# Early gather of the first two expert slots: a separate DRAM copy of the normalised rows, and a full-row gather afterwards

A Trainium2 kernel in raw Bass, reviewed for correctness before it was run.

## The reference

~~~python
import numpy as np
import jax
import jax.numpy as jnp
def _softmax(x, axis=-1):
    return jax.nn.softmax(x, axis=axis)
def _gelu(x):
    return jax.nn.gelu(x, approximate=True)
def _silu(x):
    return jax.nn.silu(x)
def _sigmoid(x):
    return jax.nn.sigmoid(x)
def _layernorm(x, axis=-1, eps=1e-05):
    m = jnp.mean(x, axis=axis, keepdims=True)
    v = jnp.var(x, axis=axis, keepdims=True)
    return (x - m) / jnp.sqrt(v + eps)
def _scatter_add(tgt, idx, src, axis=0):
    return tgt.at[idx].add(src)
def _segment_sum(src, seg, n):
    return jax.ops.segment_sum(src, seg, n)
kernel_name = 'mk_seq_postln_d1_jaxref_r8_bedf1a'
def setup_inputs(seed: int=0):
    np.random.seed(seed)
    _w = jnp.asarray
    def _L0_attn_setup():
        import jax, jax.numpy as jnp
        import numpy as np
        HIDDEN = 256
        HEADS = 8
        HEAD_DIM = HIDDEN // HEADS
        EPS = 1e-05
        def _position_thetas(head_dim, scale=10000.0):
            x = jnp.linspace(0.0, 1.0, head_dim // 2)
            thetas = 1.0 / scale ** x
            return jnp.repeat(thetas, 2)
        def _decay_gammas(num_heads):
            x = jnp.linspace(np.log(1 / 32), np.log(1 / 64), num_heads)
            return 1.0 - jnp.exp(x)
        def _decay_mask(n, s, gammas):
            qpos = jnp.arange(n, dtype=jnp.float32)[:, None]
            kpos = jnp.arange(s, dtype=jnp.float32)[None, :]
            dist = qpos - kpos
            dist = jnp.where(dist < 0, jnp.inf, dist)
            return gammas[:, None, None] ** dist[None]
        def _multiply_by_i(x):
            xe = x[..., ::2]
            xo = x[..., 1::2]
            return jnp.stack((-xo, xe), axis=-1).reshape(x.shape)
        def _theta_shift(x, sin, cos):
            return x * cos + _multiply_by_i(x) * sin
        key = jax.random.key(seed)
        ks = jax.random.split(key, 10)
        std = 0.02
        x = jax.random.normal(ks[0], (2, 512, HIDDEN), dtype=jnp.float32)
        def lin(k):
            return jax.random.normal(k, (HIDDEN, HIDDEN), dtype=jnp.float32) * std
        return {'x': x, 'w_q': lin(ks[1]), 'b_q': jnp.zeros((HIDDEN,), jnp.float32), 'w_k': lin(ks[2]), 'b_k': jnp.zeros((HIDDEN,), jnp.float32), 'w_v': lin(ks[3]), 'b_v': jnp.zeros((HIDDEN,), jnp.float32), 'w_g': lin(ks[4]), 'b_g': jnp.zeros((HIDDEN,), jnp.float32), 'w_o': lin(ks[5]), 'b_o': jnp.zeros((HIDDEN,), jnp.float32), 'gn_weight': jnp.ones((HIDDEN,), jnp.float32), 'gn_bias': jnp.zeros((HIDDEN,), jnp.float32)}
    _L0_attn_in = _L0_attn_setup()
    def _L0_ffn_setup():
        import jax, jax.numpy as jnp
        import numpy as np
        E, H, I = (8, 256, 512)
        TOP_K = 1
        B, S = (1, 256)
        key = jax.random.key(seed)
        ks = jax.random.split(key, 7)
        std = 0.02
        return {'hidden_states': jax.random.normal(ks[0], (B, S, H), dtype=jnp.float32), 'router_w': jax.random.normal(ks[1], (E, H), dtype=jnp.float32) * std, 'gate_up_proj': jax.random.normal(ks[2], (E, H, 2 * I), dtype=jnp.float32) * std, 'down_proj': jax.random.normal(ks[3], (E, I, H), dtype=jnp.float32) * std, 'shared_gate_w': jax.random.normal(ks[4], (H, I), dtype=jnp.float32) * std, 'shared_up_w': jax.random.normal(ks[5], (H, I), dtype=jnp.float32) * std, 'shared_down_w': jax.random.normal(ks[6], (I, H), dtype=jnp.float32) * std}
    _L0_ffn_in = _L0_ffn_setup()
    _d = {'L0_attn_x': _L0_attn_in['x'], 'L0_attn_w_q': _L0_attn_in['w_q'], 'L0_attn_b_q': _L0_attn_in['b_q'], 'L0_attn_w_k': _L0_attn_in['w_k'], 'L0_attn_b_k': _L0_attn_in['b_k'], 'L0_attn_w_v': _L0_attn_in['w_v'], 'L0_attn_b_v': _L0_attn_in['b_v'], 'L0_attn_w_g': _L0_attn_in['w_g'], 'L0_attn_b_g': _L0_attn_in['b_g'], 'L0_attn_w_o': _L0_attn_in['w_o'], 'L0_attn_b_o': _L0_attn_in['b_o'], 'L0_attn_gn_weight': _L0_attn_in['gn_weight'], 'L0_attn_gn_bias': _L0_attn_in['gn_bias'], 'L0_ffn_router_w': _L0_ffn_in['router_w'], 'L0_ffn_gate_up_proj': _L0_ffn_in['gate_up_proj'], 'L0_ffn_down_proj': _L0_ffn_in['down_proj'], 'L0_ffn_shared_gate_w': _L0_ffn_in['shared_gate_w'], 'L0_ffn_shared_up_w': _L0_ffn_in['shared_up_w'], 'L0_ffn_shared_down_w': _L0_ffn_in['shared_down_w']}
    _x0 = _d['L0_attn_x']
    _d['L0_attn_x'] = jax.random.normal(jax.random.fold_in(jax.random.key(seed), 1), (16, 256, 256), dtype=_x0.dtype)
    del _x0
    return _d
def reference(L0_attn_x, L0_attn_w_q, L0_attn_b_q, L0_attn_w_k, L0_attn_b_k, L0_attn_w_v, L0_attn_b_v, L0_attn_w_g, L0_attn_b_g, L0_attn_w_o, L0_attn_b_o, L0_attn_gn_weight, L0_attn_gn_bias, L0_ffn_router_w, L0_ffn_gate_up_proj, L0_ffn_down_proj, L0_ffn_shared_gate_w, L0_ffn_shared_up_w, L0_ffn_shared_down_w):
    def _L0_attn_ref(x, w_q, b_q, w_k, b_k, w_v, b_v, w_g, b_g, w_o, b_o, gn_weight, gn_bias):
        import jax, jax.numpy as jnp
        import numpy as np
        HIDDEN = 256
        HEADS = 8
        HEAD_DIM = HIDDEN // HEADS
        EPS = 1e-05
        def _position_thetas(head_dim, scale=10000.0):
            x = jnp.linspace(0.0, 1.0, head_dim // 2)
            thetas = 1.0 / scale ** x
            return jnp.repeat(thetas, 2)
        def _decay_gammas(num_heads):
            x = jnp.linspace(np.log(1 / 32), np.log(1 / 64), num_heads)
            return 1.0 - jnp.exp(x)
        def _decay_mask(n, s, gammas):
            qpos = jnp.arange(n, dtype=jnp.float32)[:, None]
            kpos = jnp.arange(s, dtype=jnp.float32)[None, :]
            dist = qpos - kpos
            dist = jnp.where(dist < 0, jnp.inf, dist)
            return gammas[:, None, None] ** dist[None]
        def _multiply_by_i(x):
            xe = x[..., ::2]
            xo = x[..., 1::2]
            return jnp.stack((-xo, xe), axis=-1).reshape(x.shape)
        def _theta_shift(x, sin, cos):
            return x * cos + _multiply_by_i(x) * sin
        B, N, _ = x.shape
        q = x @ w_q + b_q
        k = x @ w_k + b_k
        v = x @ w_v + b_v
        g = x @ w_g + b_g
        def split(t):
            return t.reshape(B, N, HEADS, HEAD_DIM).transpose(0, 2, 1, 3)
        q, k, v = (split(q), split(k), split(v))
        thetas = _position_thetas(HEAD_DIM)
        pos = jnp.arange(N, dtype=jnp.float32)[:, None] * thetas[None, :]
        sin = jnp.sin(pos)[None, None]
        cos = jnp.cos(pos)[None, None]
        q = _theta_shift(q, sin, cos)
        k = _theta_shift(k, sin, cos)
        gammas = _decay_gammas(HEADS)
        mask = _decay_mask(N, N, gammas)
        scale = HEAD_DIM ** 0.5
        sim = jnp.einsum('bhnd,bhsd->bhns', q, k / scale) * mask[None]
        ret = jnp.einsum('bhns,bhsd->bhnd', sim, v)
        ret = ret.transpose(0, 2, 1, 3).reshape(B, N, HIDDEN)
        r = ret.reshape(B, N, HEADS, HEAD_DIM)
        mean = r.mean(axis=-1, keepdims=True)
        var = r.var(axis=-1, keepdims=True)
        r = (r - mean) / jnp.sqrt(var + EPS)
        ret = r.reshape(B, N, HIDDEN) * gn_weight + gn_bias
        gate = jax.nn.silu(g) * ret
        return gate @ w_o + b_o
    def _L0_ffn_ref(hidden_states, router_w, gate_up_proj, down_proj, shared_gate_w, shared_up_w, shared_down_w):
        import jax, jax.numpy as jnp
        import numpy as np
        E, H, I = (8, 256, 512)
        TOP_K = 1
        B, S = (1, 256)
        orig_shape = hidden_states.shape
        x = hidden_states.reshape(-1, H)
        T = x.shape[0]
        logits = x @ router_w.T
        top_vals, top_idx = jax.lax.top_k(logits, TOP_K)
        scores = jnp.full_like(logits, -jnp.inf)
        scores = scores.at[jnp.arange(T)[:, None], top_idx].set(top_vals)
        scores = jax.nn.sigmoid(scores.astype(jnp.float32)).astype(logits.dtype)
        xr = x[None, :, :] * scores.T[:, :, None]
        gate_up = jnp.einsum('eth,ehf->etf', xr, gate_up_proj)
        gate, up = jnp.split(gate_up, 2, axis=-1)
        routed = jnp.einsum('etf,efh->eth', up * jax.nn.silu(gate), down_proj)
        routed_sum = routed.sum(axis=0)
        shared = jax.nn.silu(x @ shared_gate_w) * (x @ shared_up_w) @ shared_down_w
        return (shared + routed_sum).reshape(orig_shape)
    x = L0_attn_x
    x = _layernorm(x + _L0_attn_ref(x, L0_attn_w_q, L0_attn_b_q, L0_attn_w_k, L0_attn_b_k, L0_attn_w_v, L0_attn_b_v, L0_attn_w_g, L0_attn_b_g, L0_attn_w_o, L0_attn_b_o, L0_attn_gn_weight, L0_attn_gn_bias), axis=-1)
    x = _layernorm(x + _L0_ffn_ref(x, L0_ffn_router_w, L0_ffn_gate_up_proj, L0_ffn_down_proj, L0_ffn_shared_gate_w, L0_ffn_shared_up_w, L0_ffn_shared_down_w), axis=-1)
    return x
_drawn_inputs = setup_inputs
def setup_inputs(seed=0):
    import zlib
    import numpy as np
    out = dict(_drawn_inputs(seed))
    spreads = {'L0_attn_b_q': (0.0, 0.409),
     'L0_attn_b_k': (0.0, 0.1),
     'L0_attn_b_v': (0.0, 0.1),
     'L0_attn_b_g': (0.0, 0.441),
     'L0_attn_b_o': (0.0, 0.1),
     'L0_attn_gn_weight': (1.0, 0.6),
     'L0_attn_gn_bias': (0.0, 0.8)}
    factors = {'L0_ffn_router_w': 6.642,
     'L0_ffn_gate_up_proj': 6.261,
     'L0_ffn_down_proj': 6.254,
     'L0_ffn_shared_gate_w': 8.0,
     'L0_ffn_shared_up_w': 8.0,
     'L0_ffn_shared_down_w': 8.0}
    for name, (base, spread) in spreads.items():
        noise = np.random.default_rng([zlib.crc32(name.encode()), seed]).standard_normal(out[name].shape)
        drawn = base * np.exp(spread * noise) if base else spread * noise
        out[name] = jnp.asarray(drawn.astype(out[name].dtype))
    for name, factor in factors.items():
        out[name] = (out[name] * factor).astype(out[name].dtype)
    return out
~~~

## The kernel before

This version passed the check below.

Parts that the change does not touch are left out, as marked.

~~~python
from contextlib import ExitStack
import numpy as np
import concourse.bass as bass
from concourse import mybir
F32 = mybir.dt.float32
F32R = mybir.dt.float32r
I32 = mybir.dt.int32
ALU = mybir.AluOpType
ACT = mybir.ActivationFunctionType
X = mybir.AxisListType.X
P = 128
SEQS, SEQ, D = 16, 256, 256
HEADS = 8
HD = D // HEADS
HALF = HD // 2
PAIRS = SEQS // 2
TOK = 2 * SEQ
TILES = TOK // P
NTILE = SEQS * SEQ // P
KT = D // P
EXPERTS, FF = 8, 512
FT = FF // P
SLOTS = NTILE + EXPERTS - 1
TOKENS = SEQS * SEQ
RING = 4
SEATS = (EXPERTS - 1) * TOKENS + SLOTS * P
SEAT = 3
EPS = 1e-5
N_IN = 13
ROUTE = 13
PASSES = ((0, 0), (0, 1), (1, 0))
def build(nc, x, w_q, b_q, w_k, b_k, w_v, b_v, w_g, b_g, w_o, b_o, gn_w, gn_b, router_w,
          gate_up, down, sh_gate, sh_up, sh_down, rotation, squares, token_seats, free_seats, out):
    ctx = ExitStack()
    with ctx:
        def scratch(name, shape, dt=F32):
            return nc.dram_tensor(name, shape, dt, kind="Internal").ap()
        def f32(ap):
            return ap.bitcast(F32)
        def tensors(stack):
            return lambda name, shape, dt=F32: stack.enter_context(nc.sbuf_tensor(name, shape, dt))
        rot_d = scratch("rot_d", [2, 2, 2, P, TOK])
        xz_d = scratch("xz_d", [TOKENS + 1, 2 * D])
        seat_d = scratch("seat_d", [SEATS, SEAT], I32)
        sb = tensors(ctx)
        ident = sb("ident", [P, P])
        causal = sb("causal", [P, P])
        before = sb("before", [P, P])
        ones = sb("ones", [P, P])
        priority = sb("priority", [P, EXPERTS])
        slot_no = sb("slot_no", [P, SLOTS])
        minus_half = sb("minus_half", [P, TILES * HEADS])
        bias_qk = sb("bias_qk", [P, 2, 2])
        bias_vg = sb("bias_vg", [P, 2 * D])
        bias_o = sb("bias_o", [P, D])
        norm_w = sb("norm_w", [P, D])
        norm_b = sb("norm_b", [P, D])
        wr = sb("wr", [P, 2, KT, EXPERTS], F32R)
        seats = sb("seats", [P, NTILE, SEAT], I32)
        stage = sb("stage", [P, TILES, SEAT], I32)
        place_i = sb("place_i", [P, TILES], I32)
        logits = sb("logits", [P, TILES, EXPERTS])
        top = sb("top", [P, TILES])
        hot = sb("hot", [P, TILES, EXPERTS])
        ranked = sb("ranked", [P, TILES, EXPERTS])
        first_of = sb("first_of", [P, TILES])
        start = sb("start", [P, TILES + 1, EXPERTS])
        spot = sb("spot", [P, TILES, EXPERTS])
        place = sb("place", [P, TILES])
        minus_one = sb("minus_one", [P, TILES])
        inv_e = sb("inv_e", [P, TILES])
        powed = sb("powed", [P, TILES])
        powed1 = sb("powed1", [P, TILES])
        zero = sb("zero", [P, EXPERTS])
        region = sb("region", [P, EXPERTS])
        seat = sb("seat", [P, RING, SEAT], I32)
        half_row = sb("half_row", [P, 2, 2], I32)
        dest = sb("dest", [P, RING], I32)
        places = ExitStack()
        with places:
            p_sb = tensors(places)
            retT = p_sb("retT", [P, 2, TOK])
            y = p_sb("y", [P, TILES, D])
            yT = p_sb("yT", [P, 2, KT, TOK], F32R)
            x_res = p_sb("x_res", [P, TILES, D])
            x1T = p_sb("x1T", [P, 2, KT, TOK], F32R)
            x1 = p_sb("x1", [P, TILES, D])
            wqk = p_sb("wqk", [P, 2, 2, KT, D], F32R)
            wvg = p_sb("wvg", [P, 2, KT, 2 * D], F32R)
            stack = [p_sb("stack_q", [96, HEADS, TOK], F32R),
                     p_sb("stack_k", [96, HEADS, TOK], F32R)]
            prod = p_sb("prod", [P, 2, 4, TOK])
# ... lines 93 to 158 left out
        duo = [ctx.enter_context(nc.psum_tensor(f"duo{i}", [P, 2, 512], F32)) for i in range(4)]
        sim_duo = (duo[1], duo[3], duo[0])
        def new(name):
            return ctx.enter_context(nc.semaphore(name))
        class sig:
# ... lines 164 to 247 left out
            ew_lo2 = new("ew_lo2")
            xsT_ps = new("xsT_ps")
            xsT_hi = new("xsT_hi")
            xsT_lo = new("xsT_lo")
            eg_ps = new("eg_ps")
            e_act_ok = new("e_act_ok")
            eh_ok = new("eh_ok")
            dest_ok = new("dest_ok")
            ehT_ps = new("ehT_ps")
            ehT_ok = new("ehT_ok")
            ed_ps = new("ed_ps")
            sum_ok = new("sum_ok")
            st2_ok = new("st2_ok")
            mv2_ok = new("mv2_ok")
            lne2_ok = new("lne2_ok")
            lnr2_ok = new("lnr2_ok")
            of_ok = new("of_ok")
            seat_in = [new(f"seat_in{i}") for i in range(RING)]
            xz_in = [new(f"xz_in{i}") for i in range(RING)]
            half_row_ok = new("half_row_ok")
            x_only_in = [new(f"x_only_in{i}") for i in range(2)]
            out_done = [new(f"out_done{i}") for i in range(RING)]
        def at(value):
            return max(value, 0) if isinstance(value, int) else value
        def apart(eng):
            eng.sem_inc(sig.apart, 1)
        def has(i):
            return not isinstance(i, int) or 0 <= i < PAIRS
        def is_short(t):
            return isinstance(t, int) and t in (1, PAIRS)
        def x1_of(p):
            return x_res if isinstance(p, int) and p == PAIRS - 1 else x1
        def is_last(t):
            return isinstance(t, int) and t == PAIRS
        def pipeline(eng, step):
            for t in range(3):
                step(t)
            with eng.Fori(3, PAIRS - 1) as t:
                step(t)
            for t in range(PAIRS - 1, PAIRS + 2):
                step(t)
        def slot_pipeline(eng, step):
# ... lines 290 to 296 left out
        def is_slot(s):
            return not isinstance(s, int) or 0 <= s < SLOTS
        def tile_rows(dram, t, q):
            v = dram.rearrange("(t q p) d -> t p q d", q=q, p=P)
            return v[t] if isinstance(t, int) else v[bass.ds(t, 1)].rearrange("a p q d -> (a p) q d")
# ... lines 302 to 305 left out
        def spread(vector, n=D):
            return bass.AP(vector.tensor, 0, [[0, P], [1, n]])
        def over(ap, n):
            return bass.AP(ap.tensor, ap.offset, [list(ap.ap[0]), [0, n], *[list(a) for a in ap.ap[1:]]])
        def each(ap, n):
            return bass.AP(ap.tensor, ap.offset, [*[list(a) for a in ap.ap], [0, n]])
        block = ctx.enter_context(nc.Block())
        @block.sync
        def _(sp):
            sp.dma_start(ident[:, :], squares[:, 0:P]).then_inc(sig.first_in, 16)
            sp.dma_start(x_in[:, :, :], tile_rows(x, 0, TILES)).then_inc(sig.xin, 16)
            sp.dma_start(bias_qk[:, 0, :], b_q.rearrange("(p two) -> p two", two=2)).then_inc(sig.first_in, 16)
            sp.dma_start(bias_qk[:, 1, :], b_k.rearrange("(p two) -> p two", two=2)).then_inc(sig.first_in, 16)
            sp.dma_start(rot[:, :, :], rotation.rearrange("p (f n) -> p f n", f=4)).then_inc(sig.first_in, 16)
            sp.dma_start(causal[:, :], squares[:, P:2 * P]).then_inc(sig.c_in, 16)
# ... lines 321 to 334 left out
            def down_in(first_, after):
                for e in range(first_, after):
                    sp.dma_start(w_dn[:, e, :, :], down[e].rearrange("(k p) n -> p k n", p=P))\
                        .then_inc(sig.edn_in, 16)
            def step(t):
                if has(t + 1):
                    sp.wait_ge(sig.xT_ps, at(t + 1))
                    sp.dma_start(x_in[:, :, :], tile_rows(x, t + 1, TILES)).then_inc(sig.xin, 16)
                if has(t - 1):
                    sp.wait_ge(sig.x1_ok, at(TILES * (t - 1)))
                    sp.dma_start(x_res[:, :, :], tile_rows(x, t - 1, TILES)).then_inc(sig.xres_in, 16)
                if has(t - 2):
                    sp.wait_ge(sig.x1_ok, at(TILES * (t - 1)))
                    sp.dma_start(tile_rows(xz_d[0:TOKENS, 0:D], t - 2, TILES), x1_of(t - 2)[:, :, :])\
                        .then_inc(sig.x1_out, 16)
                if isinstance(t, int) and t == PAIRS:
                    sp.wait_ge(sig.av_ps, 4 * PAIRS)
                    for e in range(EXPERTS):
                        sp.dma_start(w_gu[:, e, :, :], gate_up[e].rearrange("(k p) n -> p k n", p=P))\
                            .then_inc(sig.egu_in[e], 16)
                    sp.wait_ge(sig.o_ps, 2 * PAIRS)
                    down_in(0, 4)
                if isinstance(t, int) and t == PAIRS + 1:
                    sp.wait_ge(sig.x1_out, 16 * PAIRS)
                    sp.wait_ge(sig.zs_ok, 2 * (PAIRS - 1))
                    down_in(7, 8)
                    sp.wait_ge(sig.gu_ps, 2 * FT * PAIRS)
                    down_in(5, 7)
                if has(t):
                    for side in range(2):
                        sp.wait_ge(sig.split_hi, at(4 * t + 2 * side + 2))
                        apart(sp)
                        sp.wait_ge(sig.split_lo, at(4 * t + 2 * side + 2))
                        apart(sp)
                        sp.wait_ge(sig.stack_in, at(192 * t))
                        for part, places in enumerate((slice(1, 3), slice(0, 4, 3))):
                            sp.dma_start(rot_d[side, part].rearrange("e p n -> p e n"), prod[:, side, places, :])\
                                .then_inc(sig.rot_out[side], 16)
                    for side in range(2):
# ... lines 374 to 384 left out
            def sums_out(p):
                sp.wait_ge(sig.zs_ok, at(2 * (p + 1)))
                sp.dma_start(tile_rows(xz_d[0:TOKENS, D:2 * D], p, TILES), zs[:, :, :]).then_inc(sig.zs_out, 16)
            pipeline(sp, step)
            def seat_load(s, r, u):
                if is_slot(s):
                    sp.wait_ge(sig.eh_ok, at(s - RING + 1))
                    apart(sp)
                    sp.wait_ge(sig.dest_ok, at(s - RING + 1))
                    apart(sp)
                    row = sp.value_load(slot_ri[0:1, one(s)], min_val=0, max_val=SEATS - P)
                    sp.dma_start(seat[:, r, :], seat_d[bass.ds(row, P), :]).then_inc(sig.seat_in[r], 16)
            def slot_step(s, r, u):
                seat_load(s + 3, *ahead(r, u, 3))
            sp.wait_ge(sig.plan_ok, 2)
            sp.wait_ge(sig.scat, 16 * NTILE)
            seat_load(0, 0, 0)
            seat_load(1, 1, 0)
            seat_load(2, 2, 0)
            sums_out(PAIRS - 1)
            sp.wait_ge(sig.x1_out, 16 * PAIRS)
            down_in(4, 5)
            slot_pipeline(sp, slot_step)
            for r in range(RING):
                sp.wait_ge(sig.out_done[r], 16 * ((SLOTS - r + RING - 1) // RING))
        @block.scalar
        def _(act):
            def k_rows(w):
                return w.rearrange("(k p) n -> p k n", p=P)
            act.dma_start(raw_qk[:, 0, :, :], k_rows(w_q)).then_inc(sig.wqk_in, 16)
            act.dma_start(raw_qk[:, 1, :, :], k_rows(w_k)).then_inc(sig.wqk_in, 16)
            act.dma_start(raw_vg[:, :, 0:D], k_rows(w_v)).then_inc(sig.wvg_in, 16)
            act.dma_start(raw_vg[:, :, D:2 * D], k_rows(w_g)).then_inc(sig.wvg_in, 16)
            act.dma_start(raw_o[:, :, :], k_rows(w_o)).then_inc(sig.raw_in, 16)
            act.dma_start(raw_gu[:, 0, :, :], k_rows(sh_gate)).then_inc(sig.raw_in, 16)
            act.dma_start(raw_gu[:, 1, :, :], k_rows(sh_up)).then_inc(sig.raw_in, 16)
# ... lines 421 to 436 left out
            def step(t):
# ... lines 438 to 467 left out
                if isinstance(t, int) and t == PAIRS + 1:
                    act.wait_ge(sig.o_ps, 2 * PAIRS)
                    expert_hi(4)
                if has(t) and not (isinstance(t, int) and t == 0):
# ... lines 472 to 500 left out
                if is_last(t):
                    act.wait_ge(sig.av_ps, 4 * PAIRS)
                    for e in range(4):
                        expert_hi(e)
# ... lines 505 to 525 left out
            pipeline(act, step)
            act.wait_ge(sig.gu_ps, 2 * FT * PAIRS)
            expert_hi(5)
            expert_hi(6)
            act.wait_ge(sig.dn_ps, 2 * PAIRS)
            for k in range(KT):
                act.wait_ge(sig.egu_in[EXPERTS - 1], 16)
                nc.scalar.activation(w_gu_hi[:, EXPERTS - 1, k, :], w_gu[:, EXPERTS - 1, k, :], ACT.Copy)\
                    .then_inc(sig.ew_hi, 1)
            def rows_hi(s):
                if is_slot(s):
                    act.wait_ge(sig.xsT_ps, at(s + 1))
                    act.wait_ge(sig.eg_ps, at(2 * s))
                    nc.scalar.activation(xsT[:, 0, :, :], duo[3][:, 0, 0:D].rearrange("p (k n) -> p k n", k=KT),
                                         ACT.Copy).then_inc(sig.xsT_hi, 1)
            def slot_step(s, r, u):
                if is_slot(s):
                    act.wait_ge(sig.eg_ps, at(2 * s + 1))
                    act.wait_ge(sig.eh_ok, at(s))
                    nc.scalar.activation(e_act[:, :], duo[r % 2][:, 0, :], ACT.Silu, scale=f32(seat[:, r, :])[:, 2:3])\
                        .then_inc(sig.e_act_ok, 1)
                rows_hi(s + 1)
                if is_slot(s):
                    act.wait_ge(sig.ehT_ps, at(s + 1))
                    act.wait_ge(sig.ed_ps, at(s))
                    nc.scalar.activation(ehT[:, :, :], duo[2][:, 0, :].rearrange("p (f n) -> p f n", f=FT), ACT.Copy)\
                        .then_inc(sig.ehT_ok, 1)
            rows_hi(0)
            slot_pipeline(act, slot_step)
        @block.gpsimd
        def _(pool):
            nc.gpsimd.memset(minus_half[:, :], -0.5).then_inc(sig.zero_ok, 1)
            nc.gpsimd.memset(minus_one[:, :], -1.0).then_inc(sig.zero_ok, 1)
            nc.gpsimd.memset(inv_e[:, :], float(np.exp(-1.0))).then_inc(sig.zero_ok, 1)
            nc.gpsimd.memset(y[0:1, 0:2, :], 0.0).then_inc(sig.zero_ok, 1)
            pool.wait_ge(sig.zero_ok, 4)
            pool.dma_start(xz_d[TOKENS:TOKENS + 1, :], y[0:1, 0:2, :].rearrange("p q d -> p (q d)"))\
                .then_inc(sig.zrow_out, 16)
            pool.wait_ge(sig.c_in, at(16 * N_IN))
            def step(t):
                if has(t):
                    for side in range(2):
                        pool.wait_ge(sig.prod_ok, at(4 * t + 2 * side + 2))
                        nc.gpsimd.tensor_tensor(prod[:, side, 0, :], prod[:, side, 0, :], prod[:, side, 1, :],
                                                ALU.subtract).then_inc(sig.turned_ok, 1)
                        nc.gpsimd.tensor_tensor(prod[:, side, 3, :], prod[:, side, 3, :], prod[:, side, 2, :],
                                                ALU.add).then_inc(sig.turned_ok, 1)
                if has(t - 1):
                    p = t - 1
                    pool.wait_ge(sig.var_ok, at(2 * p + 2))
                    apart(pool)
                    nc.gpsimd.tensor_scalar(var_e[:, :], var[:, :], EPS, None, ALU.add).then_inc(sig.eps_ok, 1)
                    pool.wait_ge(sig.eps_ok, at(p + 1))
                    pool.wait_ge(sig.rn_ok, at(2 * p))
                    for i in range(2):
                        half = slice(16 * i, 16 * i + 16)
                        nc.gpsimd.tensor_tensor(rstd[:, half], var_e[:, half], minus_half[:, half], ALU.pow)\
                            .then_inc(sig.rstd_ok, 1)
                    if not is_short(t):
                        for i in range(2):
                            two = y[:, 2 * i:2 * i + 2, :]
                            pool.wait_ge(sig.rn_ok, at(2 * p + i + 1))
                            nc.gpsimd.tensor_tensor(two, two, over(norm_w[:, :], 2), ALU.mult).then_inc(sig.y_w, 1)
                            pool.wait_ge(sig.y_w, at(2 * p + i + 1))
                            nc.gpsimd.tensor_tensor(two, two, over(norm_b[:, :], 2), ALU.add).then_inc(sig.y_b, 1)
                            pool.wait_ge(sig.y_b, at(2 * p + i + 1))
                            pool.wait_ge(sig.gate_ok, at(TILES * (p + 1)))
# ... lines 593 to 595 left out
                    nc.gpsimd.tensor_tensor(x_res[:, :, :], x_res[:, :, :], over(bias_o[:, :], TILES),
                                            ALU.add).then_inc(sig.xb_ok, 1)
                if isinstance(t, int) and t == PAIRS + 1:
                    expert_rest(3)
# ... lines 600 to 602 left out
                if has(t - 1):
                    p = t - 1
                    pool.wait_ge(sig.mv_ok, at(TILES * (p + 1)))
                    apart(pool)
                    nc.gpsimd.tensor_scalar(ln_e[:, :], mv[:, :, 1], EPS, None, ALU.add).then_inc(sig.lne_ok, 1)
                    pool.wait_ge(sig.lne_ok, at(p + 1))
                    pool.wait_ge(sig.x1_ok, at(TILES * p))
# ... lines 610 to 613 left out
            def expert_rest(e):
                pool.wait_ge(sig.ew_hi, e + 1)
                nc.gpsimd.tensor_tensor(w_gu[:, e, :, :].bitcast(F32R), w_gu[:, e, :, :], f32(w_gu_hi[:, e, :, :]),
                                        ALU.subtract).then_inc(sig.ew_lo2, 1)
            def take_seats(p):
                pool.wait_ge(sig.scat, at(16 * TILES * p))
                pool.wait_ge(sig.free_out, 16)
                tiles = slice(TILES * p, TILES * p + TILES) if isinstance(p, int) else bass.ds(TILES * p, TILES)
                nc.gpsimd.tensor_copy(stage[:, :, 0:2], seats[:, tiles, 0:2]).then_inc(sig.ids_ok, 1)
                pool.wait_ge(sig.route, at(ROUTE * p + 2))
                nc.gpsimd.tensor_tensor(powed[:, :], inv_e[:, :], top[:, :], ALU.pow).then_inc(sig.pow_ok, 1)
                pool.wait_ge(sig.pow_ok, at(p + 1))
                apart(pool)
                nc.gpsimd.tensor_scalar(powed1[:, :], powed[:, :], 1.0, None, ALU.add).then_inc(sig.pow1_ok, 1)
                pool.wait_ge(sig.pow1_ok, at(p + 1))
                nc.gpsimd.tensor_tensor(f32(stage[:, :, :])[:, :, 2], powed1[:, :], minus_one[:, :], ALU.pow)\
                    .then_inc(sig.score_ok, 1)
                pool.wait_ge(sig.ids_ok, at(p + 1))
                apart(pool)
                pool.wait_ge(sig.score_ok, at(p + 1))
                apart(pool)
                pool.wait_ge(sig.place_ok, at(p + 1))
                apart(pool)
                for q in range(TILES):
                    pool.indirect_dma_start(seat_d, bass.IndirectOffsetOnAxis(ap=place_i[:, q:q + 1], axis=0),
                                            stage[:, q, :], None).then_inc(sig.scat, 16)
            pipeline(pool, step)
            pool.wait_ge(sig.zrow_out, 16)
            pool.wait_ge(sig.plan_ok, 2)
            pool.wait_ge(sig.x1_out, 16 * PAIRS)
            def gather(s, r, u):
                if is_slot(s):
                    pool.wait_ge(sig.sum_ok, at(s - RING + 1))
                    apart(pool)
                    pool.wait_ge(sig.seat_in[r], at(16 * (u + 1)))
                    apart(pool)
                    pool.indirect_dma_start(xz[:, r, :], None, xz_d,
                                            bass.IndirectOffsetOnAxis(ap=seat[:, r, 0:1], axis=0))\
                        .then_inc(sig.xz_in[r], 16)
                    pool.wait_ge(sig.out_done[r], at(16 * u))
                    apart(pool)
                    nc.gpsimd.tensor_copy(dest[:, r:r + 1], seat[:, r, 1:2]).then_inc(sig.dest_ok, 1)
            def slot_step(s, r, u):
                gather(s + 2, *ahead(r, u, 2))
                if is_slot(s - 1):
                    b, _ = ahead(r, u, -1)
                    pool.wait_ge(sig.mv2_ok, at(s))
                    apart(pool)
                    nc.gpsimd.tensor_scalar(ln2_e[:, :], mv2[:, 1:2], EPS, None, ALU.add).then_inc(sig.lne2_ok, 1)
                    pool.wait_ge(sig.lne2_ok, at(s))
                    pool.wait_ge(sig.of_ok, at(s - 1))
                    nc.gpsimd.tensor_tensor(ln2_r[:, :], ln2_e[:, :], minus_half[:, 0:1], ALU.pow)\
                        .then_inc(sig.lnr2_ok, 1)
                if is_slot(s - 1):
                    pool.wait_ge(sig.of_ok, at(s))
                    apart(pool)
                    pool.wait_ge(sig.dest_ok, at(s))
                    apart(pool)
                    if is_slot(s - 2):
                        c, turn = ahead(r, u, -2)
                        pool.wait_ge(sig.out_done[c], at(16 * (turn + 1)))
                        apart(pool)
                    pool.indirect_dma_start(out, bass.IndirectOffsetOnAxis(ap=dest[:, b:b + 1], axis=0),
                                            of[:, b % 2, :], None).then_inc(sig.out_done[b], 16)
            halves = xz_d.rearrange("t (two d) -> (t two) d", two=2)
            for s in range(2):
                pool.wait_ge(sig.seat_in[s], 16)
                nc.gpsimd.tensor_tensor(half_row[:, s, 0:1], seat[:, s, 0:1], seat[:, s, 0:1], ALU.add)\
                    .then_inc(sig.half_row_ok, 1)
                pool.wait_ge(sig.half_row_ok, 2 * s + 1)
                nc.gpsimd.tensor_scalar(half_row[:, s, 1:2], half_row[:, s, 0:1], 1.0, None, ALU.add)\
                    .then_inc(sig.half_row_ok, 1)
                pool.wait_ge(sig.half_row_ok, 2 * s + 2)
                pool.indirect_dma_start(xz[:, s, 0:D], None, halves,
                                        bass.IndirectOffsetOnAxis(ap=half_row[:, s, 0:1], axis=0))\
                    .then_inc(sig.x_only_in[s], 16)
                nc.gpsimd.tensor_copy(dest[:, s:s + 1], seat[:, s, 1:2]).then_inc(sig.dest_ok, 1)
            pool.wait_ge(sig.zs_out, 16 * PAIRS)
            for s in range(2):
                pool.indirect_dma_start(xz[:, s, D:2 * D], None, halves,
                                        bass.IndirectOffsetOnAxis(ap=half_row[:, s, 1:2], axis=0))\
                    .then_inc(sig.xz_in[s], 16)
            slot_pipeline(pool, slot_step)
        @block.vector
        def _(dve):
            def x_lo(t):
                for k in range(KT):
                    dve.wait_ge(sig.xT_hi, at(2 * t + k + 1))
                    dve.wait_ge(sig.vg_ps, at(TILES * t))
                    nc.vector.tensor_tensor(xT[:, 1, k, :], duo[3][:, k, :], f32(xT[:, 0, k, :]), ALU.subtract)\
                        .then_inc(sig.xT_lo, 1)
            x_lo(0)
            dve.wait_ge(sig.first_in, 16 * 4)
            dve.wait_ge(sig.wqk_in, 16 * 2)
            dve.wait_ge(sig.w_hi, 1)
            nc.vector.tensor_tensor(wqk[:, :, 1, :, :], raw_qk[:, :, :, :], f32(wqk[:, :, 0, :, :]), ALU.subtract)\
# ... lines 710 to 713 left out
            b_heads = bias_vg[:, 0:D].rearrange("p (h d) -> p h d", d=HD)
            nc.vector.tensor_reduce(mean_v[:, :, :], v_heads, X, ALU.add).then_inc(sig.center, 1)
            nc.vector.tensor_reduce(mean_b[:, :], b_heads, X, ALU.add).then_inc(sig.center, 1)
            dve.wait_ge(sig.center, at(2))
            for k in range(KT):
                nc.vector.scalar_tensor_tensor(out=v_heads[:, k], in0=each(mean_v[:, k, :], HD), scalar=-1.0 / HD,
                                               in1=v_heads[:, k], op0=ALU.mult, op1=ALU.add).then_inc(sig.center, 1)
            nc.vector.scalar_tensor_tensor(out=b_heads, in0=each(mean_b[:, :], HD), scalar=-1.0 / HD,
                                           in1=b_heads, op0=ALU.mult, op1=ALU.add).then_inc(sig.center, 1)
            dve.wait_ge(sig.w_hi, 2)
            nc.vector.tensor_tensor(wvg[:, 1, :, :], raw_vg[:, :, :], f32(wvg[:, 0, :, :]), ALU.subtract)\
                .then_inc(sig.w_lo, 1)
            def step(t):
# ... lines 727 to 772 left out
                if has(t):
                    starting = isinstance(t, int) and t == 0
                    if starting:
                        split_lo(t, 1)
                    for q in range(TILES):
                        dve.wait_ge(sig.vg_ps, at(TILES * t + q + 1))
                        dve.wait_ge(sig.av_ps, at(4 * t))
                        dve.wait_ge(sig.gate_ok, at(TILES * t))
                        nc.vector.tensor_tensor(vg[:, q, :], duo[q // 2][:, q % 2, :], bias_vg[:, :], ALU.add)\
                            .then_inc(sig.vg_ok, 1)
                    if not starting:
                        split_lo(t, 1)
                if isinstance(t, int) and t == 0:
                    later_weights_lo()
                if has(t - 1):
                    p = t - 1
                    if isinstance(p, int) and p == 0:
                        dve.wait_ge(sig.zrow_out, 16)
                    for i in range(2):
                        dve.wait_ge(sig.rstd_ok, at(2 * p + i + 1))
                        dve.wait_ge(sig.yT_ps, at(p))
                        nc.vector.tensor_tensor(
                            y[:, 2 * i:2 * i + 2, :].rearrange("p q (h d) -> p (q h) d", d=HD),
                            duo[3][:, i, :].rearrange("p (h d) -> p h d", d=HD),
                            each(rstd[:, 16 * i:16 * i + 16], HD), ALU.mult)\
                            .then_inc(sig.rn_ok, 1)
                        if is_short(t):
                            two = y[:, 2 * i:2 * i + 2, :]
                            dve.wait_ge(sig.rn_ok, 2 * p + i + 1)
                            nc.vector.tensor_tensor(two, two, over(norm_w[:, :], 2), ALU.mult).then_inc(sig.y_w, 1)
                            dve.wait_ge(sig.y_w, 2 * p + i + 1)
                            nc.vector.tensor_tensor(two, two, over(norm_b[:, :], 2), ALU.add).then_inc(sig.y_b, 1)
                            dve.wait_ge(sig.y_b, 2 * p + i + 1)
                            dve.wait_ge(sig.gate_ok, TILES * (p + 1))
                            nc.vector.tensor_tensor(two, two, gate[:, 2 * i:2 * i + 2, :], ALU.mult)\
                                .then_inc(sig.y_ok, 1)
                if has(t - 2):
# ... lines 810 to 847 left out
            def shared_sum(p, i):
# ... lines 849 to 851 left out
                nc.vector.tensor_tensor(
                    zs[:, 2 * i:2 * i + 2, :], duo[2][:, i, :].rearrange("p (q n) -> p q n", q=2),
                    x1_of(p)[:, 2 * i:2 * i + 2, :], ALU.add)\
                    .then_inc(sig.zs_ok, 1)
            def output_sum(p):
                for i in range(2):
                    dve.wait_ge(sig.o_ps, at(2 * p + i + 1))
                    dve.wait_ge(sig.xb_ok, at(p + 1))
                    nc.vector.tensor_tensor(
                        x_res[:, 2 * i:2 * i + 2, :], duo[0][:, i, :].rearrange("p (q n) -> p q n", q=2),
                        x_res[:, 2 * i:2 * i + 2, :], ALU.add)\
                        .then_inc(sig.z_ok, 1)
            def statistics(p):
                for q in range(TILES):
                    dve.wait_ge(sig.z_ok, at(2 * p + q // 2 + 1))
                    nc.vector.bn_stats(stats[:, q, :], x_res[:, q, :]).then_inc(sig.st_ok, 1)
                for q in range(TILES):
                    dve.wait_ge(sig.st_ok, at(TILES * p + q + 1))
                    apart(dve)
                    dve.wait_ge(sig.lne_ok, at(p))
                    apart(dve)
                    nc.vector.bn_aggr(mv[:, q, :], stats[:, q, :]).then_inc(sig.mv_ok, 1)
            def first_norm(p):
                for q in range(TILES):
                    dve.wait_ge(sig.lnr_ok, at(p + 1))
                    if x1_of(p) is x1:
                        dve.wait_ge(sig.x1_out, at(16 * p))
                        dve.wait_ge(sig.x1T_ps, at(p))
                        dve.wait_ge(sig.zs_ok, at(2 * p))
                    nc.vector.tensor_scalar(x1_of(p)[:, q, :], x_res[:, q, :], mv[:, q, 0:1], ln_r[:, q:q + 1],
                                            ALU.subtract, ALU.mult).then_inc(sig.x1_ok, 1)
            def later_weights_lo():
                dve.wait_ge(sig.raw_in, 16 * 5)
                for n, (lo_, raw_, hi_) in enumerate((
                        (wo[:, 1, :, :], raw_o[:, :, :], wo[:, 0, :, :]),
                        (wsgu[:, :, 1, :, :], raw_gu[:, :, :, :], wsgu[:, :, 0, :, :]),
                        (wsd[:, 1, :, :], raw_d[:, :, :], wsd[:, 0, :, :]),
                        (wr[:, 1, :, :], duo[2][:, 0, 0:KT * EXPERTS].rearrange("p (k e) -> p k e", k=KT),
                         wr[:, 0, :, :]))):
                    dve.wait_ge(sig.w_hi, n + 3)
                    nc.vector.tensor_tensor(lo_, raw_, f32(hi_), ALU.subtract).then_inc(sig.w_lo, 1)
            def split_lo(t, side):
# ... lines 894 to 901 left out
            def plan_slots():
                dve.wait_ge(sig.route, ROUTE * PAIRS)
                nc.vector.tensor_tensor(count[:, :], start[:, TILES, :], region[:, :], ALU.subtract).then_inc(sig.plan, 1)
                nc.vector.memset(zero[:, :], 0.0).then_inc(sig.plan, 1)
                dve.wait_ge(sig.plan, 2)
                nc.vector.tensor_scalar(count_up[:, :], count[:, :], float(P - 1), None, ALU.add).then_inc(sig.plan, 1)
                dve.wait_ge(sig.plan, 3)
                nc.vector.tensor_scalar(slots_i[:, :], count_up[:, :], 7, None, ALU.logical_shift_right)\
# ... lines 910 to 920 left out
                dve.wait_ge(sig.plan, 8)
                nc.vector.tensor_reduce(slot_e[:, :], passed[:, :, :], X, ALU.add).then_inc(sig.plan, 1)
                nc.vector.tensor_tensor(skipped[:, :, :], passed[:, :, :], over(skip[:, 0:EXPERTS - 1], SLOTS), ALU.mult)\
                    .then_inc(sig.plan, 1)
                dve.wait_ge(sig.plan, 10)
                nc.vector.tensor_copy(slot_ei[:, :], slot_e[:, :]).then_inc(sig.plan_ok, 1)
                nc.vector.tensor_reduce(slot_r[:, :], skipped[:, :, :], X, ALU.add).then_inc(sig.plan, 1)
                dve.wait_ge(sig.plan, 11)
                nc.vector.scalar_tensor_tensor(out=slot_row[:, :], in0=slot_no[:, :], scalar=float(P), in1=slot_r[:, :],
                                               op0=ALU.mult, op1=ALU.add).then_inc(sig.plan, 1)
                dve.wait_ge(sig.plan, 12)
                nc.vector.tensor_copy(slot_ri[:, :], slot_row[:, :]).then_inc(sig.plan_ok, 1)
# ... lines 933 to 951 left out
            def find_seats(p):
# ... lines 953 to 959 left out
                dve.wait_ge(sig.route, at(ROUTE * p + 10))
                nc.vector.tensor_tensor(spot[:, :, :], ranks, start[:, 0:TILES, :], ALU.add).then_inc(sig.route, 1)
                dve.wait_ge(sig.route, at(ROUTE * p + 11))
                dve.wait_ge(sig.hot_ok, at(p + 1))
                nc.vector.tensor_tensor(spot[:, :, :], spot[:, :, :], hot[:, :, :], ALU.mult).then_inc(sig.route, 1)
                dve.wait_ge(sig.route, at(ROUTE * p + 12))
                nc.vector.tensor_reduce(place[:, :], spot[:, :, :], X, ALU.add).then_inc(sig.route, 1)
                dve.wait_ge(sig.route, at(ROUTE * p + 13))
                dve.wait_ge(sig.scat, at(16 * TILES * p))
# ... lines 969 to 1010 left out
        def _(pe):
# ... lines 1012 to 1192 left out
            def slot_transposes(s, r, u):
                if is_slot(s):
# ... lines 1195 to 1199 left out
                    for k in range(KT):
                        last = nc.tensor.transpose(duo[3][:, 0, k * P:(k + 1) * P], xz[:, r, k * P:(k + 1) * P], ident[:, :])
                    last.then_inc(sig.xsT_ps, 1)
            gu_flat = (w_gu_hi[:, :, :, :].rearrange("p e k n -> p (e k n)"),
                       w_gu[:, :, :, :].rearrange("p e k n -> p (e k n)").bitcast(F32R))
# ... lines 1205 to 1271 left out
_INS = ["L0_attn_x", "L0_attn_w_q", "L0_attn_b_q", "L0_attn_w_k", "L0_attn_b_k", "L0_attn_w_v", "L0_attn_b_v",
# ... lines 1273 to 1275 left out
def kernel(**inputs):
# ... lines 1277 to 1280 left out
    def give(name, a):
        arrays[name] = a
        args.append(nc.dram_tensor(name, a.shape, mybir.dt.from_np(a.dtype), kind="ExternalInput").ap())
# ... lines 1284 to 1288 left out
    args.append(nc.dram_tensor("out_rows", (TOKENS + P, D), F32, kind="ExternalOutput").ap())
# ... lines 1290 to 1293 left out
~~~

## The change

The first two expert slots need their normalised rows before the shared-expert sums have reached DRAM. Instead of viewing `xz_d` as half rows and computing doubled indices in `half_row`, the kernel now also writes the normalised rows to their own tensor `x1_d`. Slots 0 and 1 gather from it directly by token id, and once the sums are out they gather whole rows from `xz_d`. This removes four small GpSimd index instructions and their waits from the path into the slot phase.

~~~diff
--- before.py
+++ after.py
@@ -39,8 +39,9 @@
             return ap.bitcast(F32)
         def tensors(stack):
             return lambda name, shape, dt=F32: stack.enter_context(nc.sbuf_tensor(name, shape, dt))
         rot_d = scratch("rot_d", [2, 2, 2, P, TOK])
+        x1_d = scratch("x1_d", [TOKENS + 1, D])
         xz_d = scratch("xz_d", [TOKENS + 1, 2 * D])
         seat_d = scratch("seat_d", [SEATS, SEAT], I32)
         sb = tensors(ctx)
         ident = sb("ident", [P, P])
@@ -73,9 +74,8 @@
         powed1 = sb("powed1", [P, TILES])
         zero = sb("zero", [P, EXPERTS])
         region = sb("region", [P, EXPERTS])
         seat = sb("seat", [P, RING, SEAT], I32)
-        half_row = sb("half_row", [P, 2, 2], I32)
         dest = sb("dest", [P, RING], I32)
         places = ExitStack()
         with places:
             p_sb = tensors(places)
@@ -263,9 +263,8 @@
             lnr2_ok = new("lnr2_ok")
             of_ok = new("of_ok")
             seat_in = [new(f"seat_in{i}") for i in range(RING)]
             xz_in = [new(f"xz_in{i}") for i in range(RING)]
-            half_row_ok = new("half_row_ok")
             x_only_in = [new(f"x_only_in{i}") for i in range(2)]
             out_done = [new(f"out_done{i}") for i in range(RING)]
         def at(value):
             return max(value, 0) if isinstance(value, int) else value
@@ -346,17 +345,19 @@
                 if has(t - 2):
                     sp.wait_ge(sig.x1_ok, at(TILES * (t - 1)))
                     sp.dma_start(tile_rows(xz_d[0:TOKENS, 0:D], t - 2, TILES), x1_of(t - 2)[:, :, :])\
                         .then_inc(sig.x1_out, 16)
+                    sp.dma_start(tile_rows(x1_d[0:TOKENS, :], t - 2, TILES), x1_of(t - 2)[:, :, :])\
+                        .then_inc(sig.x1_out, 16)
                 if isinstance(t, int) and t == PAIRS:
                     sp.wait_ge(sig.av_ps, 4 * PAIRS)
                     for e in range(EXPERTS):
                         sp.dma_start(w_gu[:, e, :, :], gate_up[e].rearrange("(k p) n -> p k n", p=P))\
                             .then_inc(sig.egu_in[e], 16)
                     sp.wait_ge(sig.o_ps, 2 * PAIRS)
                     down_in(0, 4)
                 if isinstance(t, int) and t == PAIRS + 1:
-                    sp.wait_ge(sig.x1_out, 16 * PAIRS)
+                    sp.wait_ge(sig.x1_out, 32 * PAIRS)
                     sp.wait_ge(sig.zs_ok, 2 * (PAIRS - 1))
                     down_in(7, 8)
                     sp.wait_ge(sig.gu_ps, 2 * FT * PAIRS)
                     down_in(5, 7)
@@ -401,9 +402,9 @@
             seat_load(0, 0, 0)
             seat_load(1, 1, 0)
             seat_load(2, 2, 0)
             sums_out(PAIRS - 1)
-            sp.wait_ge(sig.x1_out, 16 * PAIRS)
+            sp.wait_ge(sig.x1_out, 32 * PAIRS)
             down_in(4, 5)
             slot_pipeline(sp, slot_step)
             for r in range(RING):
                 sp.wait_ge(sig.out_done[r], 16 * ((SLOTS - r + RING - 1) // RING))
@@ -560,8 +561,9 @@
             nc.gpsimd.memset(y[0:1, 0:2, :], 0.0).then_inc(sig.zero_ok, 1)
             pool.wait_ge(sig.zero_ok, 4)
             pool.dma_start(xz_d[TOKENS:TOKENS + 1, :], y[0:1, 0:2, :].rearrange("p q d -> p (q d)"))\
                 .then_inc(sig.zrow_out, 16)
+            pool.dma_start(x1_d[TOKENS:TOKENS + 1, :], y[0:1, 0, :]).then_inc(sig.zrow_out, 16)
             pool.wait_ge(sig.c_in, at(16 * N_IN))
             def step(t):
                 if has(t):
                     for side in range(2):
@@ -637,11 +639,11 @@
                 for q in range(TILES):
                     pool.indirect_dma_start(seat_d, bass.IndirectOffsetOnAxis(ap=place_i[:, q:q + 1], axis=0),
                                             stage[:, q, :], None).then_inc(sig.scat, 16)
             pipeline(pool, step)
-            pool.wait_ge(sig.zrow_out, 16)
+            pool.wait_ge(sig.zrow_out, 32)
             pool.wait_ge(sig.plan_ok, 2)
-            pool.wait_ge(sig.x1_out, 16 * PAIRS)
+            pool.wait_ge(sig.x1_out, 32 * PAIRS)
             def gather(s, r, u):
                 if is_slot(s):
                     pool.wait_ge(sig.sum_ok, at(s - RING + 1))
                     apart(pool)
@@ -674,25 +676,19 @@
                         pool.wait_ge(sig.out_done[c], at(16 * (turn + 1)))
                         apart(pool)
                     pool.indirect_dma_start(out, bass.IndirectOffsetOnAxis(ap=dest[:, b:b + 1], axis=0),
                                             of[:, b % 2, :], None).then_inc(sig.out_done[b], 16)
-            halves = xz_d.rearrange("t (two d) -> (t two) d", two=2)
             for s in range(2):
                 pool.wait_ge(sig.seat_in[s], 16)
-                nc.gpsimd.tensor_tensor(half_row[:, s, 0:1], seat[:, s, 0:1], seat[:, s, 0:1], ALU.add)\
-                    .then_inc(sig.half_row_ok, 1)
-                pool.wait_ge(sig.half_row_ok, 2 * s + 1)
-                nc.gpsimd.tensor_scalar(half_row[:, s, 1:2], half_row[:, s, 0:1], 1.0, None, ALU.add)\
-                    .then_inc(sig.half_row_ok, 1)
-                pool.wait_ge(sig.half_row_ok, 2 * s + 2)
-                pool.indirect_dma_start(xz[:, s, 0:D], None, halves,
-                                        bass.IndirectOffsetOnAxis(ap=half_row[:, s, 0:1], axis=0))\
+                pool.indirect_dma_start(xz[:, s, 0:D], None, x1_d,
+                                        bass.IndirectOffsetOnAxis(ap=seat[:, s, 0:1], axis=0))\
                     .then_inc(sig.x_only_in[s], 16)
                 nc.gpsimd.tensor_copy(dest[:, s:s + 1], seat[:, s, 1:2]).then_inc(sig.dest_ok, 1)
             pool.wait_ge(sig.zs_out, 16 * PAIRS)
             for s in range(2):
-                pool.indirect_dma_start(xz[:, s, D:2 * D], None, halves,
-                                        bass.IndirectOffsetOnAxis(ap=half_row[:, s, 1:2], axis=0))\
+                pool.wait_ge(sig.xsT_ps, s + 1)
+                pool.indirect_dma_start(xz[:, s, :], None, xz_d,
+                                        bass.IndirectOffsetOnAxis(ap=seat[:, s, 0:1], axis=0))\
                     .then_inc(sig.xz_in[s], 16)
             slot_pipeline(pool, slot_step)
         @block.vector
         def _(dve):
@@ -786,9 +782,9 @@
                     later_weights_lo()
                 if has(t - 1):
                     p = t - 1
                     if isinstance(p, int) and p == 0:
-                        dve.wait_ge(sig.zrow_out, 16)
+                        dve.wait_ge(sig.zrow_out, 32)
                     for i in range(2):
                         dve.wait_ge(sig.rstd_ok, at(2 * p + i + 1))
                         dve.wait_ge(sig.yT_ps, at(p))
                         nc.vector.tensor_tensor(
@@ -874,9 +870,9 @@
             def first_norm(p):
                 for q in range(TILES):
                     dve.wait_ge(sig.lnr_ok, at(p + 1))
                     if x1_of(p) is x1:
-                        dve.wait_ge(sig.x1_out, at(16 * p))
+                        dve.wait_ge(sig.x1_out, at(32 * p))
                         dve.wait_ge(sig.x1T_ps, at(p))
                         dve.wait_ge(sig.zs_ok, at(2 * p))
                     nc.vector.tensor_scalar(x1_of(p)[:, q, :], x_res[:, q, :], mv[:, q, 0:1], ln_r[:, q:q + 1],
                                             ALU.subtract, ALU.mult).then_inc(sig.x1_ok, 1)
~~~

## The check

The check is the build for the chip, then a run in the instruction-level simulator with its race detector on. The run must end, and the outputs must be finite and agree with the reference within bounds. The ways it can end:

A. it passes
B. a data race: two accesses to the same memory (SBUF, PSUM or DRAM) that nothing orders, a PSUM bank conflict among them
C. a semaphore race: a wait that different increments can meet, or an increment or clear that is not ordered with a wait and can change what the wait sees
D. deadlock or hang: instructions wait on each other for ever, whether the build finds the cycle, the simulator stops, or the run times out
E. NaN or inf turns up in an output or on the way
F. wrong values: finite, but they differ from the reference by more than the check allows
G. a read of memory that was never written or still holds another tile's data, or an access out of bounds
H. the build refuses the kernel: no space, an operand or instruction that the hardware rules do not allow, or a check of the builder such as low-precision accumulation
I. the chip stops the program with an error

## The review, before the run

**Counts on `x1_out`.** Each pair now adds 32, from two DMAs that read `x1_of(t - 2)`.
- `first_norm(p)` waits `at(32 * p)`. Pair p's DMAs wait for `x1_ok` at TILES·(p+1), so only pairs 0..p-1 can have counted by then.
- The last pair writes `x_res` and skips that wait. Pairs 6 and 7 may therefore be in flight together, but the remaining visible waits ask for the full total, `32 * PAIRS` = 256.
- The `w_dn` loads that wait on `x1_out`, in `down_in(7, 8)` and `down_in(4, 5)`, wait for both copies.

**Counts on `zrow_out`.** Two DMAs read `y` and give 32. DVE, before its first write of `y`, and Pool both wait for 32. `y[0:1, 0, :]` and `x1_d[TOKENS:TOKENS + 1, :]` are both [1, 256].

**Shapes and indices.** `x1_d` is [4097, 256] and `xz[:, s, 0:D]` is [128, 256]. Free seats can use row 4096, which is zeroed. The second gather has the same form as the ordinary `gather`.

**`xz[:, s, 0:D]` is now written twice.** The order is the `x1_d` gather, `x_only_in[s]`, PE transposes, `xsT_ps`, `pool.wait_ge(sig.xsT_ps, s + 1)`, then the second gather. That closes the write-after-read and the write-after-write. The lines of `slot_transposes` that wait on `x_only_in` are hidden, but both of those semaphores exist for that purpose.

**Deadlock.** Transposes of slot 1 need slot 0's `xsT` copies, not `xz_in[1]`. Even if they depended on slot 0's sum, `xz_in[0]` is issued before Pool waits for `xsT_ps` of 2. No cycle is visible.

**`seat` reuse (least trusted).** `seat` is a ring of four. `seat_load(4)` overwrites `seat[:, 0, :]` and `seat_load(5)` overwrites `seat[:, 1, :]`. For s=4 the guards are `sig.eh_ok` ≥ 1 and `sig.dest_ok` ≥ 1.

In the ordinary `gather`, `eh_ok` follows the transposes, which follow `xz_in`, so the offset read is over. `dest_ok` is also raised later in Pool's program.

Slots 0 and 1 differ:
- Both `dest_ok` increments happen in the first Pool loop, before `pool.wait_ge(sig.zs_out, 16 * PAIRS)`.
- `eh_ok` ≥ 1 needs only the `x1_d` gather, the transposes, the gate/up matmuls and the activation. It proves that `x_only_in[0]` arrived and says nothing about `xz_in[0]`.
- The second gather, after the `zs_out` wait, reads `ap=seat[:, s, 0:1]` again as its offsets.

SP never waits for `zs_out` before its slot loop. The natural consumer of `xz_in[0]` is slot 0's output sum, which comes after `eh` of slot 0. No chain leads from the second gather's offset read to SP's `seat_load(4)`. Slot 1 has the same hole: `seat_load(5)` needs counts of 2, and both `dest_ok` increments are already given.

The old code avoided this because its late gather took offsets from `half_row`, which is private per slot and never reused. For slots 0 and 1, every `seat` read by Pool finished before `dest_ok`.

In time the late gather may well win, since it needs only a store of the sums while `eh` needs the gate/up matmuls. Values could then be right, yet the accesses remain unordered. The DMA page of the Trainium skill gives the completion semaphore as the only ordering a kernel author has for DMAs, and nothing carries `xz_in[0]` to SP. The remaining doubt is whether the detector records the offset operand as an SBUF read.

**Others.** Numerics are unchanged because `x1_d` holds the same fp32 bytes. Space is fine: one DRAM tensor is added and 16 bytes per partition are removed. The semaphore count falls by one. PSUM use is untouched.

Chances: A 23%, B 67%, C 2%, D 3%, E 1%, F 2%, G 1%, H 1%, I 0%.

Forecast: B

## The result

The version failed with a data race.

~~~text
RaceCondition: Single-core race (core 0)
WRITE(seat) without proper synchronization with prior op READ(seat) that updates xz_in0 to 16, but this WRITE only waited on xz_in0 >= 0. The current op is SDMA packets on HWDGE queue of SP (qSPDynamicHW) engines 0,1,2,3,4,5,6,7,8,9,10,11,12,13,14,15 (#206 on engine 0).
Prior Instruction I-1717 :  PL DMACopy out=[dt.float32@xz_set:[[2048, 128], [1, 512]]] in=[dt.float32@xz_d_set:[[512, 4097], [1, 512]], dt.int32@seat_set:[[12, 128], [1, 1]], R[Pool_last_index_1715]] queue=qPoolDynamic mode=Copy oob_is_err=True cce_op=AluOpType.bypass single_packet=False ant_dge_precooked=False  update:S[xz_in0]+=16
Current Instruction I-436 :  SP DMACopy out=[dt.int32@seat_set:[[12, 128], [1, 3]], R64[SP_bcreg0_lo:SP_bcreg0_hi]] in=[dt.int32@seat_d_set:R[SP_tmp_434][[3, 128], [1, 3]], R64[SP_bcreg0_lo:SP_bcreg0_hi]] queue=qSPDynamicHW mode=Copy oob_is_err=True cce_op=AluOpType.bypass single_packet=False ant_dge_precooked=True  update:S[seat_in0]+=16
~~~

## The repair

A later version passed the same check. Against the failing version:

~~~diff
--- before.py
+++ after.py
@@ -383,18 +383,20 @@
                                     .then_inc(sig.stack_in, 16)
                 if has(t - 2) and has(t - 1):
                     sums_out(t - 2)
             def sums_out(p):
                 sp.wait_ge(sig.zs_ok, at(2 * (p + 1)))
                 sp.dma_start(tile_rows(xz_d[0:TOKENS, D:2 * D], p, TILES), zs[:, :, :]).then_inc(sig.zs_out, 16)
             pipeline(sp, step)
             def seat_load(s, r, u):
                 if is_slot(s):
+                    sp.wait_ge(sig.xz_in[r], at(16 * u))
+                    apart(sp)
                     sp.wait_ge(sig.eh_ok, at(s - RING + 1))
                     apart(sp)
                     sp.wait_ge(sig.dest_ok, at(s - RING + 1))
                     apart(sp)
                     row = sp.value_load(slot_ri[0:1, one(s)], min_val=0, max_val=SEATS - P)
                     sp.dma_start(seat[:, r, :], seat_d[bass.ds(row, P), :]).then_inc(sig.seat_in[r], 16)
             def slot_step(s, r, u):
                 seat_load(s + 3, *ahead(r, u, 3))
             sp.wait_ge(sig.plan_ok, 2)
~~~

## Why

**The fault.** The change gives slots 0 and 1 a further, late reader of `seat`. After `pool.wait_ge(sig.zs_out, 16 * PAIRS)` and `pool.wait_ge(sig.xsT_ps, s + 1)`, Pool gathers `xz[:, s, :]` from `xz_d` with offsets `ap=seat[:, s, 0:1]`. That indirect DMA signals its end only on `xz_in[s]`.

SP reuses the same seats in `seat_load`. Slot 4 takes ring place 0 again, where `at(s - RING + 1)` is 1. SP waits for `eh_ok` ≥ 1 and `dest_ok` ≥ 1, then issues `sp.dma_start(seat[:, r, :], ...)`. Neither count covers the late gather:

- `dest_ok`: both early increments come from the `tensor_copy` in the first Pool loop. In Pool's program they stand before the `zs_out` wait and before the late gathers.
- `eh_ok`: slot 0's first expert stage starts from the `x1_d` half alone. Its transposes cannot need `xz_in[0]`, because Pool waits for `xsT_ps` before it issues the gather that raises `xz_in[0]`. The run confirms that no later step up to `eh_ok` brings `xz_in[0]` in.

SP's own `zs_out` store does not help. It orders SP before Pool, while the missing edge runs from Pool's gather to SP.

**The message.** I-1717 writes `[[2048, 128], [1, 512]]` of `xz`. A partition step of 2048 is `RING` × 2 × `D`, and 512 columns is a whole row, so this is the late gather and not the `x1_d` one. Its `seat` operand `[[12, 128], [1, 1]]` is the offset column, with a row of `RING` × `SEAT` = 12. It brings `xz_in0` to 16, so it is the gather for s = 0. I-436 is SP's write of three seat columns. At that write the detector could establish only `xz_in0 >= 0`.

**Why the earlier version passed.** There the late gather took its offsets from `half_row[:, s, 1:2]`, which has a private place per slot and is written only once. Pool's computation from `seat` was waited for through `half_row_ok` before the copy that raises `dest_ok`. Deleting `half_row` moved a DMA's offset read past the signal that frees the seat.

**The repair.** One line carries it: `sp.wait_ge(sig.xz_in[r], at(16 * u))` in `seat_load`. Each slot adds 16 to its ring place's `xz_in`: slots 0 and 1 through the late gathers, the rest through `gather`. At turn u the wait therefore covers every gather of turns 0 to u-1 that signals on that place's `xz_in`.

For slot 4 it asks for 16 on `xz_in[0]`, and for slot 5 for 16 on `xz_in[1]`. For the three preloads it asks for 0 and holds nothing. SP now waits on the completion of the very DMA that reads the offsets, so this is a cure and does not merely silence the check.

The `eh_ok` and `dest_ok` waits are still needed for other readers of `seat`, among them the `Silu` scale in column 2 and the copy of column 1. For slots from 2 on, the new wait appears redundant. The version before the change passed with the same ordinary `gather` and no such wait.

**Not settled.** The printed code and runs do not show whether the accompanying `apart(sp)` is needed here; it follows the pattern of the waits below it. The tool stopped at ring place 0. The printed code points to the same hole at place 1, but no message names it.

## On a chip

It could do harm: if SP's load landed before the late gather had read its offsets, slot 0 would fetch rows belonging to another slot's tokens, while `dest` still sent the result to slot 0's tokens, giving silent wrong values. This rests on the code and on the Trainium skill's page "DMA: Bandwidth & Descriptors", by which a kernel author has only the completion semaphore to order DMAs. No run shows how often the timing would go wrong, and the late gather may usually win.

## The review in hindsight

The review was right in letter and in cause. The deciding step was to set the ordinary `gather` beside slots 0 and 1 and ask what each count proves: "It proves that `x_only_in[0]` arrived and says nothing about `xz_in[0]`", and "Both `dest_ok` increments happen in the first Pool loop". It also saw that `half_row` had avoided the problem, since it was private per slot and never reused.

Its one open doubt, whether the detector records an offset operand as an SBUF read, is answered by the message: READ(seat).

One small flaw stands in the timing remark that the late gather "needs only a store of the sums". The gather also stands behind `pool.wait_ge(sig.xsT_ps, s + 1)`, so it cannot start before that slot's transposes. The forecast did not depend on this.

## What to carry to other kernels

Treat the offset column of an indirect DMA as a read of SBUF that may last until that DMA's own semaphore has its full increment. When a change points an indirect DMA at a different offset buffer, find every later writer of that buffer and check that it waits, directly or through a chain, on that DMA's completion. When one step is split into an early and a late half, a "buffer free" count raised in the early half no longer covers reads in the late half. A private index buffer that looks redundant may be what keeps a ring place free for reuse.
